# A change to a kernel

A Trainium2 kernel in Tile for eight cores. Each change is traced through the code before it is run; then its result is given, and at the end why.

## The inputs

From the reference program:

~~~python
kernel_name = 'mk_seq_postln_d1_jaxref_r2_72dee5'
_drawn_inputs = setup_float32
def setup_float32(seed: int=0):
    np.random.seed(seed)
    _w = jnp.asarray
    def _L0_attn_setup():
        import jax, jax.numpy as jnp
        import numpy as np
        D_MODEL = 512
        NUM_HEADS = 16
        B, S = (1, 2048)
        key = jax.random.key(0)
        kx, kq, kk, kv, ko = jax.random.split(key, 5)
        std = (1.0 / D_MODEL) ** 0.5
        def trunc(k):
            return std * jax.random.truncated_normal(k, -3.0, 3.0, (D_MODEL, D_MODEL), dtype=jnp.float32)
        return {'x': jax.random.normal(kx, (B, S, D_MODEL), dtype=jnp.float32), 'W_Q': trunc(kq), 'W_K': trunc(kk), 'W_V': trunc(kv), 'W_O': trunc(ko)}
    _L0_attn_in = _L0_attn_setup()
    def _L0_ffn_setup():
        import jax, jax.numpy as jnp
        import numpy as np
        B, S, D, E = (2, 1024, 512, 8)
        key = jax.random.key(0)
        ks = jax.random.split(key, 5)
        x = jax.random.normal(ks[0], (B, S, D), dtype=jnp.float32)
        router_w = jax.random.normal(ks[1], (E, D), dtype=jnp.float32) * 0.02
        router_b = jnp.zeros((E,), dtype=jnp.float32)
        expert_w = jax.random.normal(ks[2], (E, D, D), dtype=jnp.float32) * 0.02
        expert_b = jnp.zeros((E, D), dtype=jnp.float32)
        return {'x': x, 'router_w': router_w, 'router_b': router_b, 'expert_w': expert_w, 'expert_b': expert_b}
    _L0_ffn_in = _L0_ffn_setup()
    _d = {'L0_attn_x': _L0_attn_in['x'], 'L0_attn_W_Q': _L0_attn_in['W_Q'], 'L0_attn_W_K': _L0_attn_in['W_K'], 'L0_attn_W_V': _L0_attn_in['W_V'], 'L0_attn_W_O': _L0_attn_in['W_O'], 'L0_ffn_router_w': _L0_ffn_in['router_w'], 'L0_ffn_router_b': _L0_ffn_in['router_b'], 'L0_ffn_expert_w': _L0_ffn_in['expert_w'], 'L0_ffn_expert_b': _L0_ffn_in['expert_b']}
    _x0 = _d['L0_attn_x']
    _d['L0_attn_x'] = jax.random.normal(jax.random.fold_in(jax.random.key(0), 1), (8, 1024, 512), dtype=_x0.dtype)
    del _x0
    return _d
def setup_float32(seed=0):
    import zlib
    import numpy as np
    out = dict(_drawn_inputs(seed))
    spreads = {'L0_ffn_router_b': (0.0, 0.1), 'L0_ffn_expert_b': (0.0, 0.347)}
    factors = {}
    for name, (base, spread) in spreads.items():
        noise = np.random.default_rng([zlib.crc32(name.encode()), seed]).standard_normal(out[name].shape)
        drawn = base * np.exp(spread * noise) if base else spread * noise
        out[name] = jnp.asarray(drawn.astype(out[name].dtype))
    for name, factor in factors.items():
        out[name] = (out[name] * factor).astype(out[name].dtype)
    return out
def setup_inputs():
    return {k: jnp.asarray(v).astype(jnp.bfloat16) for k, v in setup_float32(0).items()}
~~~

## The kernel

This version passes the check below.

~~~python
from collections import deque
from contextlib import ExitStack
from concourse import mybir
import concourse.bass as bass
from concourse.libnrt import ArmIdentity
from concourse.replica_groups import get_dma_mask_from_physical
ALL = ("core_a", "core_b", "hbm")
def input_shard_spec():
    return {
        "L0_ffn_expert_w": (ALL, None, None),
    }
GROUPS = [(0, 1, 2, 3), (4, 5)]
GOF = {t: g for g, ts in enumerate(GROUPS) for t in ts}
NGS = [len(ts) + 7 for ts in GROUPS]
NG = max(NGS)
PER = [1.3, 1.3, 1.3, 1.7, 1.8]
FLAG = 6
LO, HI = 1e-15, 1e15
BLOCKS = [(0, 256), (256, 256), (512, 256), (768, 128), (896, 128)]
def tag(f, n):
    f.nm = n
    return f
BY_LOGICAL = {a.logical: a for a in (ArmIdentity(k, n=128) for k in range(128))}
def mask_to_0(arm, r):
    base = arm.logical - arm.logical % 8
    return get_dma_mask_from_physical(int(BY_LOGICAL[base + r]), int(BY_LOGICAL[base]))
def kernel(tc, ins, outs):
    nc = tc.nc
    bf = mybir.dt.bfloat16
    f32 = mybir.dt.float32
    ACT = mybir.ActivationFunctionType
    ALU = mybir.AluOpType
    AX = mybir.AxisListType
    out = outs[0]
    x = ins["L0_attn_x"]
    W = [ins["L0_attn_W_" + c] for c in "QKVO"]
    rw, rb = ins["L0_ffn_router_w"], ins["L0_ffn_router_b"]
    ew, eb = ins["L0_ffn_expert_w"], ins["L0_ffn_expert_b"]
    NT = 8
    groups = [list(range(8))]
    with ExitStack() as st:
        cst = st.enter_context(tc.sbuf_pool(name="cst", bufs=1))
        wk = st.enter_context(tc.sbuf_pool(name="wk", bufs=2))
        pp = st.enter_context(tc.sbuf_pool(name="pp", bufs=3))
        ps_s = st.enter_context(tc.psum_pool(name="ps_s", bufs=5))
        ps_m = st.enter_context(tc.psum_pool(name="ps_m", bufs=3))
        dr = st.enter_context(tc.tile_pool(name="dr", bufs=1, space=bass.MemoryType.DRAM))
        ident = cst.tile([128, 128], bf, name="ident")
        ones = cst.tile([128, 128], bf, name="ones")
        desc = cst.tile([128, 8], f32, name="desc")
        mhalf = cst.tile([128, 1], f32, name="mhalf")
        i32 = mybir.dt.int32
        trii = cst.tile([128, 128], bf, name="trii")
        tri = cst.tile([128, 128], bf, name="tri")
        thr = cst.tile([128, 8, 4], f32, name="thr")
        low = cst.tile([128, 8, 8], f32, name="low")
        tix = cst.tile([128, NG, 8], f32, name="tix")
        ohall = cst.tile([128, NT, 8], bf, name="ohall")
        wall = cst.tile([128, NT], f32, name="wall")
        ohpad = cst.tile([128, 2, 128], bf, name="ohpad")
        ebp = cst.tile([128, 512], bf, name="ebp")
        rbb = cst.tile([128, 8], bf, name="rbb")
        xn = cst.tile([128, NT, 512], bf, name="xn")
        wn = cst.tile([128, 4, 4, 512], bf, name="wn")
        en = cst.tile([128, 4, 512], bf, name="en")
        xv = x.rearrange("b (t p) d -> p b t d", p=128)
        def wv(i):
            return W[i].rearrange("(t p) d -> p t d", p=128)
        nc.scalar.dma_start(out=wn[:, 0], in_=wv(0))
        nc.scalar.dma_start(out=wn[:, 2], in_=wv(2))
        for arm in tc.SwitchCoreId([mybir.EngineType.SP], n=128):
            mine = xv[:, arm.logical % 8]
            nc.sync.dma_start(out=xn[:, 0:2], in_=mine[:, 0:2])
            nc.sync.dma_start(out=wn[:, 1], in_=wv(1))
            nc.sync.dma_start(out=xn[:, 2:NT], in_=mine[:, 2:NT])
        nc.sync.dma_start(out=wn[:, 3], in_=wv(3))
        nc.sync.dma_start(out=en[:], in_=ew[0].rearrange("(t p) d -> p t d", p=128))
        rwn = cst.tile([8, 512], bf, name="rwn")
        nc.sync.dma_start(out=rwn[:], in_=rw[:, :])
        nc.vector.memset(ebp[:], 0.0)
        nc.sync.dma_start(out=ebp[0:8, :], in_=eb[:, :])
        nc.sync.dma_start(out=rbb[:], in_=rb[:].unsqueeze(0).to_broadcast([128, 8]))
        zer = cst.tile([128, 512], bf, name="zer")
        nc.vector.memset(zer[:], 0.0)
        nc.vector.memset(ones[:], 1.0)
        nc.vector.memset(mhalf[:], -0.5)
        nc.gpsimd.affine_select(out=ident[:], in_=ones[:], pattern=[[-1, 128]], compare_op=ALU.is_equal, fill=0.0, base=0, channel_multiplier=1)
        nc.vector.memset(ohpad[:], 0.0)
        nc.gpsimd.affine_select(out=tri[:], in_=ones[:], pattern=[[1, 128]], compare_op=ALU.is_gt, fill=0.0, base=0, channel_multiplier=-1)
        nc.gpsimd.affine_select(out=trii[:], in_=ones[:], pattern=[[1, 128]], compare_op=ALU.is_ge, fill=0.0, base=0, channel_multiplier=-1)
        nc.vector.memset(low[:], 1.0)
        nc.gpsimd.affine_select(out=low[:], in_=low[:], pattern=[[1, 8], [-1, 8]], compare_op=ALU.is_gt, fill=0.0, base=0, channel_multiplier=0)
        nc.gpsimd.iota(thr[:], pattern=[[0, 8], [128, 4]], base=0, channel_multiplier=0, allow_small_or_imprecise_dtypes=True)
        nc.gpsimd.iota(tix[:], pattern=[[1, NG], [0, 8]], base=0, channel_multiplier=0, allow_small_or_imprecise_dtypes=True)
        nc.gpsimd.iota(desc[:], pattern=[[-1, 8]], base=8, channel_multiplier=0, allow_small_or_imprecise_dtypes=True)
        xT = cst.tile([128, 4, 1024], bf, name="xT")
        wT = cst.tile([128, 4, 4, 512], bf, name="wT")
        eT = cst.tile([128, 4, 512], bf, name="eT")
        eTall = cst.tile([128, 8, 2048], bf, name="eTall")
        rwT = cst.tile([128, 4, 8], bf, name="rwT")
        QK = cst.tile([128, 4, 2, 1024], bf, name="QK")
        V = cst.tile([128, NT, 16, 33], bf, name="V")
        nc.vector.memset(V[:, :, :, 32:33], 1.0)
        rcall = cst.tile([128, NT, 16], f32, name="rcall")
        x1 = cst.tile([128, NT, 512], bf, name="x1")
        gat = [dr.tile([8, 128, 512], bf, name=f"gat{t}")[:].rearrange("r p f -> p r f") for t in range(3)]
        gat += [wn[:, 0:2].rearrange("p a b f -> p (a b) f"), wn[:, 2:4].rearrange("p a b f -> p (a b) f")]
        gat += [cst.tile([128, 8, 514 if t == FLAG else 512], bf, name=f"gat{t}")[:] for t in range(5, 8)]
        nc.vector.memset(gat[FLAG][:, :, 512:514], 0.0)
        xs = [dr.tile([n * 128, 512], bf, name=f"xs{g}") for g, n in enumerate(NGS)]
        ys = [dr.tile([n * 128, 512], bf, name=f"ys{g}") for g, n in enumerate(NGS)]
        xg0 = cst.tile([128, NGS[0], 512], bf, name="xg0")
        yg = xn
        sloti = cst.tile([128, NT], i32, name="sloti")
        tei = [cst.tile([128, n], i32, name=f"tei{g}") for g, n in enumerate(NGS)]
        evac = [0]
        def copy_alt(o, i):
            evac[0] += 1
            if evac[0] % 2:
                nc.vector.tensor_copy(o, i)
            else:
                nc.scalar.copy(o, i)
        def transpose4(dst, srcs, cp):
            p = ps_m.tile([128, 4, 128], bf, name="tp", tag="m")
            for j, s in enumerate(srcs):
                nc.tensor.transpose(p[:, j], s, ident[:])
            cp(dst, p[:])
        def do_xT(t, cp):
            transpose4(xT[:, :, t * 128:(t + 1) * 128], [xn[:, t, c * 128:(c + 1) * 128] for c in range(4)], cp)
        def do_wT(i, c, cp):
            transpose4(wT[:, i, c].rearrange("p (t o) -> p t o", t=4), [wn[:, i, t, c * 128:(c + 1) * 128] for t in range(4)], cp)
        def do_qk(hg, t0, n, cp):
            for i0 in range(0, n, 256):
                pq = ps_m.tile([128, 2, 256], f32, name="pq", tag="m")
                ts = slice(t0 + i0, t0 + i0 + 256)
                for i in range(2):
                    for c in range(4):
                        nc.tensor.matmul(pq[:, i], wT[:, i, c, hg * 128:(hg + 1) * 128], xT[:, c, ts], start=c == 0, stop=c == 3)
                cp(QK[:, hg, :, ts], pq[:])
        def do_v(t, cp):
            pv = ps_m.tile([128, 512], f32, name="pv", tag="m")
            for c in range(4):
                nc.tensor.matmul(pv[:], xT[:, c, t * 128:(t + 1) * 128], wT[:, 2, c], start=c == 0, stop=c == 3)
            cp(V[:, t, :, 0:32], pv[:].rearrange("p (h d) -> p h d", h=16))
        vcp = nc.vector.tensor_copy
        order = ExitStack()
        order.enter_context(tc.manual_schedule(engines={mybir.EngineType.PE, mybir.EngineType.SP}))
        for t in range(2):
            do_xT(t, copy_alt)
        for i in range(2):
            for c in range(4):
                do_wT(i, c, copy_alt)
        for hg in range(4):
            do_qk(hg, 0, 256, vcp)
        for c in range(4):
            do_wT(2, c, copy_alt)
        for t in range(2):
            do_v(t, vcp)
        with tc.collective(replica_groups=groups, shared_outs=[eTall[:]] + gat, sems=NT + 1) as cc:
            def expert_bcast():
                inc = cc.remote_dma_broadcast_einops(eTall[:], eT[:].rearrange("p c o -> p (c o)"), remote_sem=cc.sems[NT], repeat="R p f -> S p R f")
                cc.wait_inc(cc.sems[NT], inc, acquire=[eTall[:]])
            def do_eT(c):
                transpose4(eT[:, c].rearrange("p (t o) -> p t o", t=4), [en[:, t, c * 128:(c + 1) * 128] for t in range(4)], vcp)
            def do_rwT():
                p = ps_m.tile([128, 4, 8], bf, name="tpr", tag="m")
                for c in range(4):
                    nc.tensor.transpose(p[:, c], rwn[:, c * 128:(c + 1) * 128], ident[0:8, 0:8])
                vcp(rwT[:], p[:])
            def layernorm(dst, h, on_act=False):
                st6 = wk.tile([128, 6], f32, name="st6")
                mv = wk.tile([128, 2], f32, name="mv")
                rs = wk.tile([128, 1], f32, name="rs")
                nc.vector.bn_stats(st6[:], h)
                nc.vector.bn_aggr(mv[:], st6[:])
                nc.vector.tensor_scalar_add(rs[:], mv[:, 1:2], 1e-5)
                nc.gpsimd.tensor_tensor(rs[:], rs[:], mhalf[:], op=ALU.pow)
                if on_act:
                    nb = wk.tile([128, 1], f32, name="nb")
                    nc.vector.scalar_tensor_tensor(nb[:], mv[:, 0:1], -1.0, rs[:], op0=ALU.mult, op1=ALU.mult)
                    nc.scalar.activation(dst, h, ACT.Identity, bias=nb[:], scale=rs[:])
                else:
                    nc.vector.tensor_scalar(dst, h, mv[:, 0:1], rs[:], op0=ALU.subtract, op1=ALU.mult)
            yns = {}
            state = {"tail": False}
            def post_yT(t):
                yT = wk.tile([128, 4, 128], bf, name="yT")
                transpose4(yT[:], [yns[t][:, c * 128:(c + 1) * 128] for c in range(4)], vcp)
                state[t] = dict(yT=yT)
            def post_o(t):
                yT = state[t]["yT"]
                po = ps_m.tile([128, 512], f32, name="po", tag="m")
                for c in range(4):
                    nc.tensor.matmul(po[:], yT[:, c], wT[:, 3, c], start=c == 0, stop=c == 3)
                h = wk.tile([128, 512], f32, name="h")
                nc.vector.tensor_add(h[:], po[:], xn[:, t])
                layernorm(x1[:, t], h[:])
            def post_x1T(t):
                x1T = wk.tile([128, 4, 128], bf, name="x1T", bufs=3)
                transpose4(x1T[:], [x1[:, t, c * 128:(c + 1) * 128] for c in range(4)], vcp)
                state[t]["x1T"] = x1T
            def post_router(t):
                x1T = state[t]["x1T"]
                pl = ps_m.tile([128, 8], f32, name="pl", tag="m")
                for c in range(4):
                    nc.tensor.matmul(pl[:], x1T[:, c], rwT[:, c], start=c == 0, stop=c == 3)
                lg = wk.tile([128, 8], f32, name="lg")
                lmax = wk.tile([128, 1], f32, name="lmax")
                nlm = wk.tile([128, 1], f32, name="nlm")
                ex = wk.tile([128, 8], f32, name="ex")
                sm = wk.tile([128, 1], f32, name="sm")
                oh = wk.tile([128, 8], f32, name="oh", bufs=3)
                m2 = wk.tile([128, 1], f32, name="m2")
                nc.vector.tensor_add(lg[:], pl[:], rbb[:])
                nc.vector.reduce_max(lmax[:], lg[:], axis=AX.X)
                nc.vector.tensor_scalar_mul(nlm[:], lmax[:], -1.0)
                nc.scalar.activation(ex[:], lg[:], ACT.Exp, bias=nlm[:], accum_out=sm[:])
                nc.vector.scalar_tensor_tensor(oh[:], lg[:], lmax[:], desc[:], op0=ALU.is_ge, op1=ALU.mult)
                nc.vector.reduce_max(m2[:], oh[:], axis=AX.X)
                if t in GOF:
                    nc.vector.tensor_scalar(ohall[:, t], oh[:], m2[:], None, op0=ALU.is_equal)
                else:
                    nc.vector.tensor_scalar(oh[:], oh[:], m2[:], None, op0=ALU.is_equal)
                nc.vector.reciprocal(wall[:, t:t + 1], sm[:])
                state[t].update(oh=oh)
            def post_ohT(t):
                op = ohpad[:, t % 2]
                nc.vector.tensor_copy(op[:, 0:8], ohall[:, t] if t in GOF else state[t]["oh"][:])
                pt = ps_m.tile([128, 128], bf, name="pt", tag="m")
                nc.tensor.transpose(pt[:], op, ident[:])
                ohT = wk.tile([128, 128], bf, name="ohT", bufs=8)
                vcp(ohT[:], pt[:])
                state[t]["ohT"] = ohT
            def post_bias(t, dense=False):
                ohT = state[t]["ohT"]
                pb = ps_s.tile([128, 512], f32, name="s") if state["tail"] else ps_m.tile([128, 512], f32, name="pb", tag="m")
                nc.tensor.matmul(pb[:], ohT[:], ebp[:], start=True, stop=dense or t not in GOF)
                if t in GOF and not dense:
                    nc.tensor.matmul(pb[:], ident[:], yg[:, t], start=False, stop=True)
                    state[t]["acc"] = pb
                else:
                    acc = wk.tile([128, 512], f32, name="acc", bufs=1)
                    vcp(acc[:], pb[:])
                    state[t]["acc"] = acc
            def post_expert(t, e):
                x1T, acc, oh = state[t]["x1T"], state[t]["acc"], state[t]["oh"]
                pe = ps_s.tile([128, 512], f32, name="s") if t == 7 else ps_m.tile([128, 512], f32, name="pe", tag="m")
                for c in range(4):
                    nc.tensor.matmul(pe[:], x1T[:, c], eTall[:, e, c * 512:(c + 1) * 512], start=c == 0, stop=c == 3)
                nc.vector.scalar_tensor_tensor(acc[:], pe[:], oh[:, e:e + 1], acc[:], op0=ALU.mult, op1=ALU.add)
            def unsafe_rows(ot):
                ok = wk.tile([128, 128], bf, name="ok", bufs=1)
                cn = wk.tile([128, 1], f32, name="cn", bufs=1)
                rc = rcall[:].rearrange("p t h -> p (t h)")
                nc.vector.tensor_scalar(ok[:], rc, LO, None, op0=ALU.is_ge)
                nc.vector.scalar_tensor_tensor(ok[:], rc, HI, ok[:], op0=ALU.is_le, op1=ALU.mult)
                nc.vector.tensor_reduce(cn[:], ok[:], axis=AX.X, op=ALU.add)
                nc.vector.tensor_scalar(ot[:, 512:514], cn[:].to_broadcast([128, 2]), -1.0, 128.0, op0=ALU.mult, op1=ALU.add)
            def any_unsafe():
                fs = wk.tile([128, 1], f32, name="fs", bufs=1)
                fb = wk.tile([128, 1], bf, name="fb", bufs=1)
                fi = wk.tile([128, 1], i32, name="fi", bufs=1)
                nc.vector.tensor_reduce(fs[:], gat[FLAG][:, 1:8, 512], axis=AX.X, op=ALU.add)
                nc.vector.tensor_add(fb[:], fs[:], state["ot", FLAG][:, 512:513])
                pf = ps_m.tile([128, 1], f32, name="pf", tag="m")
                nc.tensor.matmul(pf[:], ones[:], fb[:], start=True, stop=True)
                vcp(fi[:], pf[:])
                return nc.values_load(fi[0:1, 0:1], min_val=0, max_val=1 << 20, skip_runtime_bounds_check_because="a sum of at most 131072 counts")
            def safe_attention(t):
                yns[t] = wk.tile([128, 512], bf, name="yn", bufs=4)
                PT = xT[:, 0:1].rearrange("p a (k q) -> p (a k) q", q=128)
                n = (t + 1) * 128
                sc = float(32 ** -0.5)
                for h in range(16):
                    r, hg = h % 4 * 32, h // 4
                    mx = wk.tile([128, 2], f32, name="mx", bufs=1)
                    nb = wk.tile([128, 1], f32, name="nbs", bufs=1)
                    rc = wk.tile([128, 1], f32, name="rc", bufs=1)
                    P = pp.tile([128, 4, 512], bf, name="P")
                    hs = []
                    for i, c0 in enumerate(range(0, n, 512)):
                        w = min(512, n - c0)
                        s = ps_s.tile([128, 512], f32, name="s")
                        nc.tensor.matmul(s[:, 0:w], QK[r:r + 32, hg, 0, t * 128:t * 128 + 128], QK[r:r + 32, hg, 1, c0:c0 + w], start=True, stop=True, tile_position=(r, 0))
                        hh = wk.tile([128, 512], f32, name="h")
                        vcp(hh[:, 0:w], s[:, 0:w])
                        if c0 + w == n:
                            v = hh[:, w - 128:w]
                            nc.gpsimd.affine_select(out=v, in_=v, pattern=[[-1, 128]], compare_op=ALU.is_ge, fill=-3.0e38, base=0, channel_multiplier=1)
                        nc.vector.reduce_max(mx[:, i:i + 1], hh[:, 0:w], axis=AX.X)
                        hs.append((i, w, hh))
                    if len(hs) == 2:
                        nc.vector.tensor_tensor(mx[:, 0:1], mx[:, 0:1], mx[:, 1:2], op=ALU.max)
                    nc.vector.tensor_scalar_mul(nb[:], mx[:, 0:1], -sc)
                    for i, w, hh in hs:
                        nc.scalar.activation(P[:, i, 0:w], hh[:, 0:w], ACT.Exp, bias=nb[:], scale=sc)
                    for k0 in range(0, t + 1, 4):
                        m = min(4, t + 1 - k0)
                        p = ps_m.tile([128, 4, 128], bf, name="tp", tag="m")
                        for k in range(m):
                            nc.tensor.transpose(p[:, k], P[:, k0 // 4, k * 128:k * 128 + 128], ident[:])
                        vcp(PT[:, k0:k0 + m], p[:, 0:m])
                    y = ps_m.tile([128, 33], f32, name="y", tag="m")
                    for k in range(t + 1):
                        nc.tensor.matmul(y[:], PT[:, k], V[:, k, h], start=k == 0, stop=k == t)
                    nc.vector.reciprocal(rc[:], y[:, 32:33])
                    nc.vector.tensor_scalar(yns[t][:, h * 32:h * 32 + 32], y[:, 0:32], rc[:], None, op0=ALU.mult)
            def safe_path():
                with tc.For_i(0, 8) as b:
                    nc.sync.dma_start(out=xn[:], in_=xv[:, bass.ds(b, 1)].rearrange("p b t d -> p (b t) d"))
                    for t in range(NT):
                        do_xT(t, vcp)
                    for hg in range(4):
                        do_qk(hg, 0, 1024, vcp)
                    for t in range(NT):
                        do_v(t, vcp)
                    for t in range(NT):
                        safe_attention(t)
                        post_yT(t)
                        post_o(t)
                        post_x1T(t)
                        post_router(t)
                        if t in GOF:
                            vcp(state[t]["oh"][:], ohall[:, t])
                        post_ohT(t)
                        post_bias(t, True)
                        for e in range(8):
                            post_expert(t, e)
                        ot = wk.tile([128, 512], bf, name="ot", bufs=3)
                        h2 = wk.tile([128, 512], f32, name="h")
                        nc.vector.scalar_tensor_tensor(h2[:], state[t]["acc"][:], wall[:, t:t + 1], x1[:, t], op0=ALU.mult, op1=ALU.add)
                        layernorm(ot[:], h2[:])
                        nc.sync.dma_start(out=out[bass.ds(b, 1), t * 128:t * 128 + 128, :].rearrange("b p d -> (b p) d"), in_=ot[:])
            def post_final(t):
                if t == FLAG:
                    ot = cst.tile([128, 514], bf, name="otf")
                    unsafe_rows(ot)
                else:
                    ot = wk.tile([128, 512], bf, name="ot", bufs=3)
                text = ot[:, 0:512]
                h2 = wk.tile([128, 512], f32, name="h")
                nc.vector.scalar_tensor_tensor(h2[:], state[t]["acc"][:], wall[:, t:t + 1], x1[:, t], op0=ALU.mult, op1=ALU.add)
                layernorm(text, h2[:], state["tail"])
                for arm in tc.SwitchCoreId([mybir.EngineType.Pool], n=128):
                    r = arm.logical % 8
                    if r == 0:
                        cc.wait_inc(cc.sems[t], sum(mask_to_0(arm, k).bit_count() for k in range(1, 8)), acquire=[gat[t][:, 1:8]])
                    else:
                        to = BY_LOGICAL[arm.logical - r]
                        cc.remote_dma(gat[t][:, r], ot[:], remote_sem=cc.sems[t], pid=to.pa.pnc, routing_id=arm.pa.rid, dma_engine_mask=mask_to_0(arm, r))
                state["ot", t] = ot
            def post_store(t):
                for arm in tc.SwitchCoreId([mybir.EngineType.SP], n=128):
                    if arm.logical % 8 == 0:
                        nc.sync.dma_start(out=out[0, t * 128:t * 128 + 128, :], in_=state["ot", t][:, 0:512])
                        nc.sync.dma_start(out=out[1:8, t * 128:t * 128 + 128, :].rearrange("r p f -> p r f"), in_=gat[t][:, 1:8, 0:512])
            def dispatch(g):
                ts = GROUPS[g]
                n, ng = len(ts), NGS[g]
                a, b = ts[0], ts[-1] + 1
                cum = ps_m.tile([128, n + 1, 8], f32, name="cum", tag="m")
                for t in range(n + 1):
                    if t < n:
                        nc.tensor.matmul(cum[:, t], tri[:], ohall[:, a + t], start=t == 0, stop=True, skip_group_check=True)
                    for u in range(t):
                        nc.tensor.matmul(cum[:, t], ones[:], ohall[:, a + u], start=False, stop=t == n and u == n - 1, skip_group_check=True)
                cnt = wk.tile([128, 8, 4], f32, name="cnt", bufs=1)
                T = wk.tile([128, 8], f32, name="T", bufs=1)
                S8 = wk.tile([128, 8, 8], f32, name="S8", bufs=1)
                S = wk.tile([128, 8], f32, name="S", bufs=1)
                En = wk.tile([128, 8], f32, name="En", bufs=1)
                S128 = wk.tile([128, 8], f32, name="S128", bufs=1)
                sl = wk.tile([128, 4, 8], f32, name="sl", bufs=1)
                slot = wk.tile([128, 4], f32, name="slot", bufs=1)
                ti = wk.tile([128, NG, 8], f32, name="ti", bufs=1)
                te = wk.tile([128, NG], f32, name="te", bufs=1)
                nc.vector.tensor_tensor(cnt[:], cum[:, n].unsqueeze(2).to_broadcast([128, 8, 4]), thr[:], op=ALU.is_gt)
                nc.vector.tensor_reduce(T[:], cnt[:], axis=AX.X, op=ALU.add)
                nc.vector.tensor_tensor(S8[:], T[:].unsqueeze(1).to_broadcast([128, 8, 8]), low[:], op=ALU.mult)
                nc.vector.tensor_reduce(S[:], S8[:], axis=AX.X, op=ALU.add)
                nc.vector.tensor_scalar_mul(S128[:], S[:], 128.0)
                nc.vector.tensor_tensor(sl[:, 0:n], cum[:, 0:n], S128[:].unsqueeze(1).to_broadcast([128, n, 8]), op=ALU.add)
                nc.vector.tensor_tensor(sl[:, 0:n], sl[:, 0:n], ohall[:, a:b], op=ALU.mult)
                nc.vector.tensor_reduce(slot[:, 0:n], sl[:, 0:n], axis=AX.X, op=ALU.add)
                nc.vector.tensor_scalar_min(sloti[:, a:b], slot[:, 0:n], float(ng * 128 - 1))
                sc = []
                for t in ts:
                    i = nc.gpsimd.indirect_dma_start(out=xs[g][:, :], out_offset=bass.IndirectOffsetOnAxis(ap=sloti[:, t:t + 1], axis=0), in_=x1[:, t], in_offset=None)
                    for k in sc:
                        tc.declare_no_dep(i.ins, k.ins, reason="the scatters write distinct rows")
                    sc.append(i)
                state["sc", g] = sc
                nc.vector.tensor_add(En[:], S[:], T[:])
                nc.vector.tensor_tensor(ti[:, 0:ng], En[:].unsqueeze(1).to_broadcast([128, ng, 8]), tix[:, 0:ng], op=ALU.is_le)
                nc.vector.tensor_reduce(te[:, 0:ng], ti[:, 0:ng], axis=AX.X, op=ALU.add)
                nc.vector.tensor_scalar_min(te[:, 0:ng], te[:, 0:ng], 7.0)
                nc.vector.tensor_copy(tei[g][:], te[:, 0:ng])
            def gload(g):
                ng = NGS[g]
                parts = [(xg0[:, 0:2], 0, 2), (xg0[:, 2:6], 2, 6), (xg0[:, 6:ng], 6, ng)] if g == 0 else [(xT[:].rearrange("p a (b f) -> p (a b) f", f=512), 0, 8), (en[:], 8, ng)]
                for buf, a, b in parts:
                    ld = nc.sync.dma_start(out=buf[:, 0:b - a], in_=xs[g][a * 128:b * 128, :].rearrange("(i p) d -> p i d", p=128))
                    for k in state["sc", g]:
                        tc.add_manual_dep(ld.ins, k.ins.name, mybir.DependencyInfo(mybir.DependencyClass.Sync, mybir.DependencyReason.DATA), reason="reads the scattered rows")
                    for i in range(a, b):
                        state["xg", g, i] = buf[:, i - a]
            def greg(g, i):
                state["reg", g, i] = nc.values_load(
                    tei[g][0:1, i:i + 1], engines=(mybir.EngineType.PE,), min_val=0, max_val=7,
                    skip_runtime_bounds_check_because="a count of expert ends clamped to 7")
            def gx(g, i):
                xgT = wk.tile([128, 4, 128], bf, name="xgT", bufs=2)
                transpose4(xgT[:], [state["xg", g, i][:, c * 128:(c + 1) * 128] for c in range(4)], nc.scalar.copy if state["tail"] else vcp)
                state["g", g, i] = xgT
            def gm(g, i):
                xgT = state["g", g, i]
                r = state["reg", g, i]
                pe = ps_m.tile([128, 512], f32, name="pe", tag="m")
                for c in range(4):
                    nc.tensor.matmul(pe[:], xgT[:, c], eTall[:, bass.ds(r, 1), c * 512:(c + 1) * 512].rearrange("p a f -> p (a f)"), start=c == 0, stop=c == 3)
                ysb = wk.tile([128, 512], bf, name="ysb", bufs=8)
                nc.scalar.copy(ysb[:], pe[:])
                nc.gpsimd.dma_start(out=ys[g][i * 128:(i + 1) * 128, :], in_=ysb[:])
            def combine(g):
                for t in GROUPS[g]:
                    nc.gpsimd.indirect_dma_start(out=yg[:, t], out_offset=None, in_=ys[g][:, :], in_offset=bass.IndirectOffsetOnAxis(ap=sloti[:, t:t + 1], axis=0))
            def zero_xs():
                for g, n in enumerate(NGS):
                    nc.sync.dma_start(out=xs[g][:, :].rearrange("(i p) d -> p i d", p=128), in_=zer[:].unsqueeze(1).to_broadcast([128, n, 512]))
            def item(cost, f, *a):
                return cost, tag(lambda: f(*a), f.__name__+str(a[:2]))
            done = set()
            def proj(f, *a):
                f(*a)
                done.add((f, *a[:2]))
            def l_proj(q0):
                t = q0 // 128
                return ([item(0.3, proj, do_xT, t, vcp), item(0.3, proj, do_xT, t + 1, vcp), item(1.05, proj, do_qk, 0, q0, 256, vcp),
                         item(1.05, proj, do_v, t, vcp), item(1.05, proj, do_v, t + 1, vcp)]
                        + [item(1.05, proj, do_qk, hg, q0, 256, copy_alt if q0 < 768 else vcp) for hg in range(1, 4)])
            def need(*key):
                while key not in done:
                    c, f = fill.popleft()
                    f(); print("LOG", bi, hg, round(clk[0],1), c, getattr(f,"nm",""))
                    clk[0] += c
            def chain_of(q0, nq, *end):
                ts = range(q0 // 128, (q0 + nq) // 128)
                return ([[item(0.3, post_yT, t) for t in ts], [item(1.05, post_o, t) for t in ts]] + ([[]] if nq > 128 else [])
                        + [[item(0.3, post_x1T, t) for t in ts], [item(0.2, post_router, t) for t in ts], [item(0.07, post_ohT, t) for t in ts] + list(end)])
            def l_group(g):
                r = [item(0.3, gx, g, 0)]
                for i in range(NGS[g]):
                    if i + 1 < NGS[g]:
                        r.append(item(0.3, gx, g, i + 1))
                    if i + 4 < NGS[g]:
                        r.append(item(0.1, greg, g, i + 4))
                    r.append(item(1.05, gm, g, i))
                return r
            def l_out(ts):
                r = []
                for t in ts:
                    r.append(item(0.35, post_bias, t))
                    if t not in GOF:
                        r += [item(1.05, post_expert, t, e) for e in range(8)]
                    r.append(item(0, post_final, t))
                    r.append(item(0, post_store, t))
                return r
            chain = deque()
            fill = deque()
            lazy = []
            clk = [0.0]
            def lazily(delay, items):
                lazy.extend((clk[0] + delay, c, f) for c, f in items)
            def consume(budget, stage=True):
                todo = deque(chain.popleft() if stage and chain else ())
                while todo or budget > 0:
                    late = next((v for v in lazy if v[0] <= clk[0]), None)
                    if todo:
                        c, f = todo.popleft()
                    elif fill:
                        c, f = fill.popleft()
                    elif late:
                        lazy.remove(late)
                        _, c, f = late
                    else:
                        return
                    f(); print("LOG", bi, hg, round(clk[0],1), c, getattr(f,"nm",""))
                    budget -= c
                    clk[0] += c
            def start(g):
                dispatch(g)
                gload(g)
                lazily(6, [item(0.1, greg, g, i) for i in range(4)])
                lazily(12, l_group(g) + [item(0, finish, g)])
            def finish(g):
                combine(g)
                lazy[0:0] = [(clk[0] + 7, c, f) for c, f in l_out(GROUPS[g])]
            def av(q0, nq, hg, yp, kts, Ps, last):
                nkt, nqt = (q0 + nq) // 128, nq // 128
                for kt in kts:
                    if kt > 1:
                        need(do_v, kt, vcp)
                for i, kt in enumerate(kts):
                    o0 = max(0, kt * 128 - q0)
                    for h in range(4):
                        for a in range(o0 // 128, nqt):
                            nc.tensor.matmul(yp[:, a, h], Ps[:, h, i * nq + a * 128 - o0:i * nq + a * 128 - o0 + 128], V[:, kt, hg * 4 + h],
                                             start=kt == 0 and h == 0 and a == 0, stop=kt == nkt - 1 or (a == 0 and nqt == 2 and kt == nkt - 2), skip_group_check=True)
                if last:
                    t0 = q0 // 128
                    rc = rcall[:, t0:t0 + nqt, hg * 4:hg * 4 + 4].unsqueeze(3)
                    nc.vector.reciprocal(rc, yp[:, :, :, 32:33])
                    for a in range(nqt):
                        nc.vector.tensor_tensor(yns[t0 + a][:, hg * 128:(hg + 1) * 128].rearrange("p (h d) -> p h d", h=4), yp[:, a, :, 0:32],
                                                rcall[:, t0 + a, hg * 4:hg * 4 + 4].unsqueeze(2).to_broadcast([128, 4, 32]), op=ALU.mult)
            fill.extend(l_proj(256) + [item(0, zero_xs)] + [item(0.3, do_wT, 3, c, vcp) for c in range(4)] + [item(0.3, do_rwT)])
            fill.extend(l_proj(512) + [item(0.3, do_eT, c) for c in range(4)] + [item(0, expert_bcast)] + l_proj(768))
            pend = None
            for bi, (q0, nq) in enumerate(BLOCKS):
                kpu = 512 // nq
                nkt = (q0 + nq) // 128
                nqt = nq // 128
                def after_first(b):
                    end = {1: [item(0.5, start, 0)], 2: [item(0.5, start, 1)]}
                    end.update({b: [item(0, lambda t=t: lazily(0, l_out((t,))))] for b, t in ((3, 6), (4, 7))})
                    stages = chain_of(*BLOCKS[b], *end.get(b, ()))
                    for i, v in enumerate(stages):
                        if i < len(chain):
                            chain[i] = chain[i] + v
                        else:
                            chain.append(v)
                per = PER[bi]
                for a in range(nqt):
                    yns[q0 // 128 + a] = wk.tile([128, 512], bf, name="yn", bufs=4)
                for hg in range(4):
                    yp = None
                    for k0 in range(0, nkt, kpu):
                        kts = list(range(k0, min(nkt, k0 + kpu)))
                        ss = []
                        if q0:
                            need(do_qk, hg, q0 // 256 * 256)
                        for h in range(4):
                            s = ps_s.tile([128, 512], f32, name="s")
                            ss.append(s)
                        n = 0
                        for i, kt in enumerate(kts):
                            o0 = max(0, kt * 128 - q0)
                            n = i * nq + nq - o0
                            for h in range(4):
                                r = h * 32
                                nc.tensor.matmul(ss[h][:, i * nq:n], QK[r:r + 32, hg, 1, kt * 128:(kt + 1) * 128],
                                                 QK[r:r + 32, hg, 0, q0 + o0:q0 + nq], start=True, stop=True, tile_position=(r, 0))
                        Ps = pp.tile([128, 4, 512], bf, name="P")
                        for h in range(4):
                            nc.scalar.activation(Ps[:, h, 0:n], ss[h][:, 0:n], ACT.Exp, scale=float(32 ** -0.5))
                        for i, kt in enumerate(kts):
                            if kt * 128 >= q0:
                                v = Ps[:, :, i * nq:i * nq + 128]
                                if i == 1 and nq == 256:
                                    nc.gpsimd.affine_select(out=v, in_=v, pattern=[[0, 4], [1, 128]], compare_op=ALU.is_ge, fill=0.0, base=0, channel_multiplier=-1)
                                else:
                                    nc.vector.tensor_tensor(v, v, trii[:].unsqueeze(1).to_broadcast([128, 4, 128]), op=ALU.mult)
                        c = clk[0]
                        clk[0] += 1.0
                        consume(per)
                        clk[0] = max(clk[0], c + 2.1)
                        if pend is not None:
                            av(*pend)
                        if bi and hg == 0 and k0 == 0:
                            after_first(bi - 1)
                        if yp is None:
                            yp = ps_m.tile([128, nqt, 4, 33], f32, name="yp", tag="m")
                        pend = (q0, nq, hg, yp, kts, Ps, kts[-1] == nkt - 1)
            av(*pend)
            after_first(4)
            state["tail"] = True
            while chain or lazy:
                c = clk[0]
                consume(2.4)
                clk[0] = max(clk[0], c + 1.0)
            unsafe = any_unsafe()
            order.close()
        with tc.If(unsafe):
            safe_path()
~~~

## The check

Each version is built for the chip and then run in the instruction-level simulator with its race detector on. The run must end, and the outputs must be finite and agree with the reference within bounds. A version can fail by a data race, a semaphore race, a deadlock, NaN or inf, wrong values, a read of memory that it has not written, or a refusal by the build. The simulator fills memory that was never written with NaN and refuses most reads of bytes that still belong to an earlier tile. Tile gives a tile its slot at its first write; tiles of one tag take their slots in the order in which the code first writes them, while other ready work may be reordered; a deadlock over slots is found when the kernel is built.

## Change 1, to the kernel above

~~~diff
--- before.py
+++ after.py
@@ -14,6 +14,7 @@
 NGS = [len(ts) + 7 for ts in GROUPS]
 NG = max(NGS)
 PER = [1.3, 1.3, 1.3, 1.7, 1.8]
+TAIL = [1.0, 4.2, 1.0, 3.2, 1.0, 2.4]
 FLAG = 6
 LO, HI = 1e-15, 1e15
 BLOCKS = [(0, 256), (256, 256), (512, 256), (768, 128), (896, 128)]
@@ -144,7 +145,7 @@
             cp(V[:, t, :, 0:32], pv[:].rearrange("p (h d) -> p h d", h=16))
         vcp = nc.vector.tensor_copy
         order = ExitStack()
-        order.enter_context(tc.manual_schedule(engines={mybir.EngineType.PE, mybir.EngineType.SP}))
+        order.enter_context(tc.manual_schedule(engines={mybir.EngineType.PE, mybir.EngineType.SP, mybir.EngineType.Pool}))
         for t in range(2):
             do_xT(t, copy_alt)
         for i in range(2):
@@ -175,12 +176,14 @@
                 nc.vector.bn_aggr(mv[:], st6[:])
                 nc.vector.tensor_scalar_add(rs[:], mv[:, 1:2], 1e-5)
                 nc.gpsimd.tensor_tensor(rs[:], rs[:], mhalf[:], op=ALU.pow)
+                last = None
                 if on_act:
                     nb = wk.tile([128, 1], f32, name="nb")
-                    nc.vector.scalar_tensor_tensor(nb[:], mv[:, 0:1], -1.0, rs[:], op0=ALU.mult, op1=ALU.mult)
+                    last = nc.vector.scalar_tensor_tensor(nb[:], mv[:, 0:1], -1.0, rs[:], op0=ALU.mult, op1=ALU.mult)
                     nc.scalar.activation(dst, h, ACT.Identity, bias=nb[:], scale=rs[:])
                 else:
                     nc.vector.tensor_scalar(dst, h, mv[:, 0:1], rs[:], op0=ALU.subtract, op1=ALU.mult)
+                return last
             yns = {}
             state = {"tail": False}
             def post_yT(t):
@@ -260,7 +263,8 @@
                 fs = wk.tile([128, 1], f32, name="fs", bufs=1)
                 fb = wk.tile([128, 1], bf, name="fb", bufs=1)
                 fi = wk.tile([128, 1], i32, name="fi", bufs=1)
-                nc.vector.tensor_reduce(fs[:], gat[FLAG][:, 1:8, 512], axis=AX.X, op=ALU.add)
+                first = nc.vector.tensor_reduce(fs[:], gat[FLAG][:, 1:8, 512], axis=AX.X, op=ALU.add)
+                tc.add_manual_dep(first.ins, state["ln", 7].ins.name, mybir.DependencyInfo(mybir.DependencyClass.NoSync, mybir.DependencyReason.SCHED_ONLY), reason="not ahead of the last rows")
                 nc.vector.tensor_add(fb[:], fs[:], state["ot", FLAG][:, 512:513])
                 pf = ps_m.tile([128, 1], f32, name="pf", tag="m")
                 nc.tensor.matmul(pf[:], ones[:], fb[:], start=True, stop=True)
@@ -340,7 +344,12 @@
                 text = ot[:, 0:512]
                 h2 = wk.tile([128, 512], f32, name="h")
                 nc.vector.scalar_tensor_tensor(h2[:], state[t]["acc"][:], wall[:, t:t + 1], x1[:, t], op0=ALU.mult, op1=ALU.add)
-                layernorm(text, h2[:], state["tail"])
+                state["ln", t] = layernorm(text, h2[:], state["tail"])
+                state["ot", t] = ot
+                lazily(1.5, [item(0, post_send, t)])
+                lazily(4.0, [item(0, post_store, t)])
+            def post_send(t):
+                ot = state["ot", t]
                 for arm in tc.SwitchCoreId([mybir.EngineType.Pool], n=128):
                     r = arm.logical % 8
                     if r == 0:
@@ -348,7 +357,6 @@
                     else:
                         to = BY_LOGICAL[arm.logical - r]
                         cc.remote_dma(gat[t][:, r], ot[:], remote_sem=cc.sems[t], pid=to.pa.pnc, routing_id=arm.pa.rid, dma_engine_mask=mask_to_0(arm, r))
-                state["ot", t] = ot
             def post_store(t):
                 for arm in tc.SwitchCoreId([mybir.EngineType.SP], n=128):
                     if arm.logical % 8 == 0:
@@ -420,7 +428,7 @@
                     nc.tensor.matmul(pe[:], xgT[:, c], eTall[:, bass.ds(r, 1), c * 512:(c + 1) * 512].rearrange("p a f -> p (a f)"), start=c == 0, stop=c == 3)
                 ysb = wk.tile([128, 512], bf, name="ysb", bufs=8)
                 nc.scalar.copy(ysb[:], pe[:])
-                nc.gpsimd.dma_start(out=ys[g][i * 128:(i + 1) * 128, :], in_=ysb[:])
+                nc.sync.dma_start(out=ys[g][i * 128:(i + 1) * 128, :], in_=ysb[:])
             def combine(g):
                 for t in GROUPS[g]:
                     nc.gpsimd.indirect_dma_start(out=yg[:, t], out_offset=None, in_=ys[g][:, :], in_offset=bass.IndirectOffsetOnAxis(ap=sloti[:, t:t + 1], axis=0))
@@ -463,7 +471,6 @@
                     if t not in GOF:
                         r += [item(1.05, post_expert, t, e) for e in range(8)]
                     r.append(item(0, post_final, t))
-                    r.append(item(0, post_store, t))
                 return r
             chain = deque()
             fill = deque()
@@ -493,7 +500,7 @@
                 lazily(6, [item(0.1, greg, g, i) for i in range(4)])
                 lazily(12, l_group(g) + [item(0, finish, g)])
             def finish(g):
-                combine(g)
+                lazily(2.5, [item(0, combine, g)])
                 lazy[0:0] = [(clk[0] + 7, c, f) for c, f in l_out(GROUPS[g])]
             def av(q0, nq, hg, yp, kts, Ps, last):
                 nkt, nqt = (q0 + nq) // 128, nq // 128
@@ -576,7 +583,7 @@
             state["tail"] = True
             while chain or lazy:
                 c = clk[0]
-                consume(2.4)
+                consume(TAIL[5 - len(chain)] if chain else 2.4)
                 clk[0] = max(clk[0], c + 1.0)
             unsafe = any_unsafe()
             order.close()
~~~

### Trace

1. Diff, hunk by hunk.
- `TAIL`: six tail budgets, indexed by `5 - len(chain)`.
- `manual_schedule` gains Pool, so Pool runs in the order the code emits.
- `layernorm` returns the DVE instruction that makes `nb`, or None.
- `any_unsafe`: a NoSync edge from `state["ln", 7]` to the first reduce.
- `post_final` no longer sends. It queues `post_send` at +1.5 and `post_store` at +4.0. The tag `ot` (wk, bufs=3), `gat[t]` and `cc.sems[t]` are touched.
- The `ysb` store moves from the gpsimd queue to sync.
- `l_out` loses its `post_store`.
- `finish` appends `combine` at +2.5, while `l_out` still goes to the front of `lazy` at +7.
- The tail loop uses `TAIL`.

2. `TAIL` index. Block 4 has eight units and `after_first(3)` adds five stages after its first, so the chain is empty before `after_first(4)`. That adds five stages (nq=128 has no empty stage). The lengths 5..1 give indices 0..4, in range.

3. `state["ln", 7]`. Tile 7's `l_out` is queued by `after_first(4)`, after which `state["tail"] = True`. `on_act` is therefore true and the value is an instruction, not None. Closed.

4. The `ysb` store. A bf16 SBUF to bf16 DRAM copy from sync involves no cast, and the Trainium skill's DMA page lets SP issue a plain copy. Tile tracks the read of `ysb` and the write of `ys[g]`. Closed.

5. Can `l_out` overtake what it needs? `consume` takes the first entry in `lazy` that is due: `next((v for v in lazy if v[0] <= clk[0]), None)`. List position decides, not the earliest due time. The clock therefore has to be run.
- Block 0 ends at 11.2 and block 1 at 32.94. In block 2, `fill` empties at 47.54.
- `start(0)` runs at 50.78 in unit 7, so `l_group(0)` is due at 62.78. Block 2 ends at 62.24.
- Block 3: unit 1 ends at 64.99 (gx0, gx1, greg4, gm0), and units 2 to 6 end at 68.04, 71.14, 73.89, 76.64 and 79.49. In unit 7 `start(1)` runs at 80.63, so `l_group(1)` is due at 92.63. Unit 8 ends at 85.33.
- Block 4: unit 1 ends at 88.73 and unit 2 (through gm10) at 92.43.
- Unit 3: `post_o(6)` ends at 94.48, then `finish(0)`. `combine(0)` is due at 96.98, at the list's end. `l_out` for tiles 0..3 is due at 101.48, at the front. Group 1's entries lie between.

6. Next units.
- Unit 4: x1T 6, then greg4, gm0, gx2 and greg5 of group 1, ending at 98.33.
- Unit 5: router 6, gm1, gx3, greg6, gm2, ending at 102.03. Group 1's entries are due and stand ahead of `combine(0)`.
- Unit 6: the clock is 103.03, and after `post_ohT(6)` 103.10. `l_out` for tile 6 is appended. The first due entry is now `post_bias(0)` at the front (101.48 ≤ 103.10).

`post_bias(0)` emits `nc.tensor.matmul(pb[:], ident[:], yg[:, t], start=False, stop=True)`. `yg = xn`, and `combine(0)` has not been emitted. `yg[:, 0]` still holds the x rows. Tile dependencies follow code order, so the matmul reads x and the gather becomes a later overwrite. This is a finite wrong value: a real fault, if the kernel gets as far as running.

7. Are the four finals followed by their sends soon enough for `ot`? In unit 6, `post_final(0)` through `post_final(3)` all come out, at costs of 0.35 per bias, ending about 104.5. Each appends its send and store at the end of `lazy`. Before `send0` then stand: the rest of `l_group(1)`, `finish(1)`, `combine(0)`, and all of tile 6's `l_out`.

`ot` has bufs=3, and tiles 0, 1, 2 take the slots. Tile 3's first write is `nc.vector.tensor_scalar(dst, h, ...)` (tail is still False). It needs tile 0's slot, which is released only after `post_send(0)` and `post_store(0)` have read it.

8. Does that wait alone form a cycle? DVE is not in manual order, so other ready DVE work may pass the blocked write. The pow for tile 3 does not need `ot`, and Pool gets past it. One blocked write does not close a cycle; it must hold something that Pool needs before `post_send(0)`.

9. What the blocked write holds: it reads `h`, `mv` and `rs` of tile 3. In `wk` these tags have two slots (`bufs=2`). The next layernorm takes `post_final(2)`'s slots, and the second one after tile 3 needs `post_final(3)`'s. So the question is whether two layernorms are emitted after `post_final(3)` and before `post_send(0)`.
- Units 7 and 8 run gm3..gm6 of group 1, ending at 108.4 and 112.1. `send0` is due, yet behind them.
- Tail 1 (1.0): yT 7, gx8, gm7, ending at 113.75.
- Tail 2 (4.2): `post_o(7)`, the first such layernorm. Then gm8, and `finish(1)` at 115.85 (`l_out` for tiles 4, 5 in front, due 122.85). Then `combine(0)`, bias 6 and two experts, ending at 118.3.
- Tail 3 (1.0): x1T 7, one expert, 119.65.
- Tail 4 (3.2): router 7, three experts, 123.0.
- Tail 5 (1.0): ohT 7 to 123.07, then front entries `post_bias(4)` and `post_final(4)`, the second layernorm.

`post_send(0)` is still behind the last two experts and `post_final(6)`. Even if the clock figures were slightly off, `post_final(6)` precedes `send0` in the list and would itself be that second layernorm. The conclusion does not hinge on small clock differences.

10. The cycle, with Pool in code order.
- `nc.gpsimd.tensor_tensor(rs[:], rs[:], mhalf[:], op=ALU.pow)` of tile 4 stands before `post_send(0)` on Pool.
- That pow needs tile 4's `rs`, written into tile 3's slot (and `h` likewise).
- That slot is free only after tile 3's `ot` write.
- That write needs tile 0's `ot` slot.
- That slot needs `post_send(0)`, behind the pow on Pool.

Nothing breaks the ring. The old code emitted each send inside `post_final`, so tile 0's release never stood behind a later pow. `post_final(6)` uses `otf` in cst, which spares `ot` but still uses `rs` and `h`.

11. Other places. A core-0 `wait_inc` meets sends emitted in the same order on the other cores, and `cc.sems[t]` stays one per tile, so no new semaphore mixing appears. `combine(1)` is likewise passed by `post_bias(4)`, a second instance of step 6.

12. Ranking. The slot cycle among `ot`, `rs`/`h` and Pool's fixed order is certain from the emission order, and it is found while the kernel is built. The stale read of `yg` would give finite wrong values only at run time, so it comes second. The forecast is a deadlock at the build.

Verdict before the run: it deadlocks (chance of passing: 2 in 100).

### Result

The version deadlocked.

~~~text
concourse.bass_interp.DeadlockException: Deadlock detected!
Tile ot_3097 (needed by I-3107, InstTensorScalarPtr from kernel.py::185) is waiting for a slot of tag 'ot' (without tag= or offset=, a tile's tag is its name) of pool 'wk' (bufs=3); all of that tag's slots are held by ot_3055, ot_3069, ot_3083.
Tile h_3443 (needed by I-3444, InstTensorScalarPtr from kernel.py::346) is waiting for a slot of tag 'h' (without tag= or offset=, a tile's tag is its name) of pool 'wk' (bufs=2); all of that tag's slots are held by h_3098, h_3427.
Tile acc_4142 (needed by I-4143, InstTensorCopy from kernel.py::246) is waiting for a slot of tag 'acc' (without tag= or offset=, a tile's tag is its name) of pool 'wk' (bufs=1); all of that tag's slots are held by acc_3353.
Tile s_4162 (needed by I-4163, InstMatmult from kernel.py::252) is waiting for a slot of tag 's' (without tag= or offset=, a tile's tag is its name) of pool 'ps_s' (bufs=5); all of that tag's slots are held by s_3439, s_4140, s_4144, s_4150, s_4156.
If the tiles on a line above must be live at the same time, raise bufs= for their tag or give some of them another tag.
Core 0, ins I-3438, InstActivation from kernel.py::183 deadlocked waiting for instruction I-3107, InstTensorScalarPtr from kernel.py::185 to start in instruction I-3438
Core 0, ins I-3448, InstBNStats from kernel.py::175 deadlocked waiting for instruction I-3444, InstTensorScalarPtr from kernel.py::346 to complete in instruction I-3448
Core 0, ins I-3449, InstBNStatsAggregate from kernel.py::176 deadlocked waiting for instruction I-3448, InstBNStats from kernel.py::175 to complete in instruction I-3449
Core 0, ins I-3450, InstTensorScalarPtr from kernel.py::177 deadlocked waiting for instruction I-3449, InstBNStatsAggregate from kernel.py::176 to complete in instruction I-3450
Core 0, ins I-3451, InstTensorTensor from kernel.py::178 deadlocked waiting for instruction I-3450, InstTensorScalarPtr from kernel.py::177 to complete in instruction I-3451
[cut]
~~~

## Trying a fix

Steps 9 and 10 found this: `ot_3097` is tile 3's `ot`, its three slots held; `h_3443` waits while `h_3098` keeps one of two slots. Step 6's overtaken `combine` is mended too. The repair here emits the send and store before their slot's reuse, and each gather before its readers.

~~~diff
--- before.py
+++ after.py
@@ -341,4 +341,7 @@
                     unsafe_rows(ot)
                 else:
+                    for v in [v for o in owed[-3:-2] for v in o if v in posts]:
+                        posts.remove(v)
+                        v[2]()
                     ot = wk.tile([128, 512], bf, name="ot", bufs=3)
                 text = ot[:, 0:512]
@@ -347,6 +350,8 @@
                 state["ln", t] = layernorm(text, h2[:], state["tail"])
                 state["ot", t] = ot
-                lazily(1.5, [item(0, post_send, t)])
-                lazily(4.0, [item(0, post_store, t)])
+                mine = [(clk[0] + 1.5, *item(0, post_send, t)), (clk[0] + 4.0, *item(0, post_store, t))]
+                posts.extend(mine)
+                if t != FLAG:
+                    owed.append(mine)
             def post_send(t):
                 ot = state["ot", t]
@@ -476,4 +481,6 @@
             fill = deque()
             lazy = []
+            posts = []
+            owed = []
             clk = [0.0]
             def lazily(delay, items):
@@ -482,5 +489,5 @@
                 todo = deque(chain.popleft() if stage and chain else ())
                 while todo or budget > 0:
-                    late = next((v for v in lazy if v[0] <= clk[0]), None)
+                    late = next((v for v in posts + lazy if v[0] <= clk[0]), None)
                     if todo:
                         c, f = todo.popleft()
@@ -488,5 +495,5 @@
                         c, f = fill.popleft()
                     elif late:
-                        lazy.remove(late)
+                        (posts if late in posts else lazy).remove(late)
                         _, c, f = late
                     else:
@@ -501,6 +508,5 @@
                 lazily(12, l_group(g) + [item(0, finish, g)])
             def finish(g):
-                lazily(2.5, [item(0, combine, g)])
-                lazy[0:0] = [(clk[0] + 7, c, f) for c, f in l_out(GROUPS[g])]
+                lazy[0:0] = [(clk[0] + 2.5, *item(0, combine, g))] + [(clk[0] + 7, c, f) for c, f in l_out(GROUPS[g])]
             def av(q0, nq, hg, yp, kts, Ps, last):
                 nkt, nqt = (q0 + nq) // 128, nq // 128
@@ -582,5 +588,5 @@
             after_first(4)
             state["tail"] = True
-            while chain or lazy:
+            while chain or lazy or posts:
                 c = clk[0]
                 consume(TAIL[5 - len(chain)] if chain else 2.4)
~~~

Before a fourth `ot` is written, the send and store of the tile three back are emitted, so no slot waits on later code. `combine` stands before its readers and falls due earlier. No buffer is added. The tail loop drains `posts`, so `any_unsafe` still follows every send. The remaining risk is a fault the deadlock hid, such as Pool's fixed order around the collective or a race at run time. A pass is likely. Chance of passing: 84 in 100.

The patched version passed the check.

The run confirms that the patched version builds and passes the check; it was not run on a chip. The patch cures the slot ring by emission order. It gives up both delays for tile 0, whose send and store may come out before tile 3's final. The `combine` hunk was not tested alone. The opening of this section credits steps 9 and 10 whole, yet their slot link is false. The forecast's "no slot waits on later code" was shown for `ot` alone.

## Why change 1 failed

The blocked `ot` write keeps one `h` slot. The next `post_final` (likely tile 4) gets the other, but its `ot` write I-3438 must follow I-3107 in tag order, so h_3427 stays held. The one after (likely tile 5) finds both slots taken, and I-3444, I-3448 to I-3450 and the Pool pow I-3451 wait in turn.

By the code's clock, `post_send(0)` is emitted after that pow. The change put Pool under `manual_schedule`, so the send cannot pass it and the first `ot` slot is never freed. The message shows the slots and waits; the ring's last link, Pool's order, comes from the code.

The earlier kernel sent inside `post_final`, with `post_store` the next item and Pool free to reorder. The patch emits both readers before their slot is claimed again.

On a chip. The build stops while the instructions are being ordered, so no program exists and nothing reaches a chip.

The trace in hindsight. The forecast of a deadlock was right. Steps 7 and 10 decided it: three `ot` slots, with the send behind a later pow on ordered Pool.

Step 9 is false: "the second one after tile 3 needs `post_final(3)`'s". `post_o(7)` frees its slot, which the next final reuses. Its fallback, that `post_final(6)` "would itself be that second layernorm", falls too: `otf` is outside the tag, so that final frees its `h` slot as well.

One link of step 10 is false: "written into tile 3's slot". Likely tile 4's pow was not the blocked one; that of the final after it was.

Step 6's stale `yg` read was not run. The patched version lacks it: `combine` stands in front of `l_out` in `lazy` and is due at +2.5 against +7.

To carry over. When a change delays the last reader of a small-`bufs` tag and fixes an engine's order, list what is emitted between the tile's write and that reader, and check whether any of it on that engine waits, directly or through other engines, for a slot of that tag or for a slot that a blocked write holds, counting freed slots as reusable.
